# A change to a kernel

A Trainium2 kernel in raw Bass. Each change is traced through the code before it is run; then its result is given, and at the end why.

## The inputs

The reference program's inputs, by name, type and shape:

~~~text
x: float32 [16, 256, 256]
itok_B_0_6: int32 [16]
L0_cond_down_w: float32 [8, 256, 128]
L0_cond_down_b: float32 [8, 128]
L0_cond_up_w: float32 [8, 128, 256]
L0_cond_up_b: float32 [8, 256]
L0_cond_ln_g: float32 [8, 256]
L0_cond_ln_b: float32 [8, 256]
L0_ffn_gate_w: float32 [256, 8]
L0_ffn_gate_b: float32 [8]
L0_ffn_sh_w1: float32 [256, 1024]
L0_ffn_sh_b1: float32 [1024]
L0_ffn_sh_w2: float32 [1024, 256]
L0_ffn_sh_b2: float32 [256]
L0_ffn_ew1: float32 [8, 256, 1024]
L0_ffn_eb1: float32 [8, 1024]
L0_ffn_ew2: float32 [8, 1024, 256]
L0_ffn_eb2: float32 [8, 256]
~~~

## The kernel

This version passes the check below. Parts that the changes do not touch are left out, as marked.

~~~python
import itertools
from contextlib import ExitStack
import concourse.bass as bass
from concourse import mybir
F32 = mybir.dt.float32
F16 = mybir.dt.float16
BF16 = mybir.dt.bfloat16
I32 = mybir.dt.int32
U32 = mybir.dt.uint32
ALU = mybir.AluOpType
ACT = mybir.ActivationFunctionType
AX = mybir.AxisListType
B, S, D = 16, 256, 256
NE, I = 8, 1024
P = 128
NP = B // 2
TS = 256
NF = 2 * B * S // TS
NX = NF - 1 + NE
HS = TS // 2
CAP = B * S + TS
ROWS = NE * CAP + TS
RH = 2 * D + 8
RP = RH + 8
EXPMASK = 0x7F800000
TINY = 1e-30
NOWHERE = 1 << 20
NM = NE + 4
FIRST = -7
NS = 4 * NP
def base(p):
    return 7 * p // 2 + FIRST
def at(s, o):
    return [p for p in range(NP) if s - base(p) == o]
def then(s, o):
    return [p for p in range(NP) if s - base(p) == o + (p < NP - 2)]
UNITS = [(NE, 0), (NE, 1)] + [(r, m) for r in range(NE) for m in range(2)]
NU = len(UNITS)
EARLY = 4
PT = 2
PACE = 6
MIX = NF + 1 - (NX - NF)
TILE = list(range(MIX)) + [k for j in range(NX - NF) for k in ((NF + j, MIX + j) if j < NX - NF - 1 else (NF + j,))]
READ = MIX - (NX - MIX) - 1
DONE = 23
def blocks(n):
    return 2 if TILE[n] < NF else 1
def cell(k, n):
    return slice(k * NX + TILE[n], k * NX + TILE[n] + 1)
def upto(n):
    return sum(blocks(k) for k in range(n))
def seen(p, hi):
    return p + 1 + (p > 0 or hi == 4)
def turns(p):
    return 16 * 4 * len(range(p % 3 + (3 if p % 3 < PT else 0), p + 1, 3))
def late(n, c, d):
    return [u for u in range(EARLY, NU) if 4 * n + c - PACE * (u - EARLY) == d]
def adaln_moe(nc, x, xt, ids, wpack, vecs, gnb, gate_w, gate_b, w1, w2, b1, b2, out):
    ctx = ExitStack()
    with ctx:
        def sb(name, shape, dt):
            return ctx.enter_context(nc.sbuf_tensor(name, shape, dt))
        def sem(name):
            return ctx.enter_context(nc.semaphore(name))
        xs_d = nc.dram_tensor("xs_rows", (ROWS, RH // 2), I32, kind="Internal").ap()
        wreg = sb("wreg", [P, NE * 4096], F32)
        hf = sb("hf", [P, 4, 512], F32)
        hh = sb("hh", [P, 2, 4096], F16)
        hl = sb("hl", [P, 2, 4096], F16)
        stage = sb("stage", [P, 2, 2048], F32)
        xT16 = sb("xT16", [P, 3, 2048], F16)
        b2w = sb("b2w", [P, 2, 2, D], F32)
        b2t = sb("b2t", [P, 3, D], F32)
        b2s = sb("b2s", [P, D], F32)
# ... lines 75 to 81 left out
        xgm = sb("xgm", [P, 6, 2, 4], F32)
        wsel = sb("wsel", [P, 4, 3, 2], F32)
        etab = sb("etab", [1, 5 * NX + 2 * NE], I32)
        we = wreg[:, :].bitcast(F16)
        weu = we.rearrange("p (e m h n) -> p e m h n", e=NE, m=2, h=2)
        wsh = weu[:, NE - 1, :, :, :]
        def carve(first, end, *sizes):
            ends = list(itertools.accumulate(sizes, initial=first))
            assert ends[-1] <= end, (ends[-1], end)
            return [wreg[:, a:a + n] for a, n in zip(ends, sizes)]
        SLOT = [4096 * i for i in range(NE + 1)]
# ... lines 93 to 119 left out
        MQ = MQ_.rearrange("p (r i q e) -> p r i q e", r=2, q=2, e=NE)
        PQ = PQ_.rearrange("p (i q e) -> p i q e", q=2, e=NE)
# ... lines 122 to 125 left out
        zpad = zpad_.bitcast(F16).rearrange("p (j n) -> p j n", j=2)
        ltri = ltri_[0:1, :].rearrange("p (a b) -> p a b", b=NE)
        lw, eq = (a[0:1, :].rearrange("p (a b) -> p a b", b=NE) for a in (lw_, eq_))
        t3 = t3_[0:1, :].rearrange("p (k n) -> p k n", n=NX)
        ge = ge_[0:1, :].rearrange("p (a b) -> p a b", b=32)
        tg = tg_[0:1, :].rearrange("p (a b) -> p a b", b=NE)
        H = [ctx.enter_context(nc.psum_tensor(f"H{i}", [P, 512], F32)) for i in range(4)]
        Y = [ctx.enter_context(nc.psum_tensor(f"Y{i}", [P, 512], F32)) for i in range(2)]
        U = ctx.enter_context(nc.psum_tensor("U", [P, 512], F32))
        Z = ctx.enter_context(nc.psum_tensor("Z", [P, 512], F32))
        XS, XI, XM = sm[:, 0:1], sm[:, 1:2], sm[:, 2:3]
        HI_, TMP, WI, HB = sm[:, 3:4], sm[:, 4:5], sm[:, 5:6], sm[:, 6:7]
        XN, GM, TMP2 = sm[:, 7:8], sm[:, 8:9], sm[:, 9:10]
        small_max = sm[0:NM, 10:11]
        GS, GI, LS = sm[:, 11:12], sm[:, 14:15], sm[:, 15:16]
        M = H[3]
        LG = M[:, 0:64].rearrange("p (i n) -> p i n", i=4)
        RANK = M[:, 64:96].rearrange("p (i e) -> p i e", e=NE)
        COUNT = U[:, 0:NE]
        MX0 = H[2]
        def z_of(b):
            return (H[0] if b == 1 else Z)[:, 0:256]
        def u_of(b):
            return {1: H[1], 3: H[2]}.get(b, U)
        def tn_of(b):
            return Y[b % 2][:, :].rearrange("p (j n) -> p j n", j=2)
        def rows_of(b):
            return xT16[:, b // 2, b % 2 * 1024:b % 2 * 1024 + 1024].rearrange("p (j n) -> p j n", j=2)
        def bound(u):
            return {0: M, 1: Y[1], 3: Z}.get(u, U)[:, 0:P]
        def part(u):
            return sm[:, 16 + u % 2:17 + u % 2]
        def leading(ap):
            return ap.bitcast(BF16)[:, 1::2]
        def scale_of(u):
            return sm[:, 12 + u % 2:13 + u % 2]
        def unit_dst(u):
            rank, m = UNITS[u]
            return wsh[:, m, :, :] if rank == NE else weu[:, rank, m, :, :]
        def xT16_of(p):
            return xT16[:, p % 3, :].rearrange("p (i a t) -> p a i t", i=4, a=4)
        def xTe_of(n):
            return xT16[:, (0, 0, 2)[n % 3], (n % 3 == 1) * 1024:(n % 3 == 1) * 1024 + 1024].rearrange("p (a t) -> p a t", a=4)
        b2f = xT16[:, 1, 0:1024].bitcast(F32).rearrange("p (j d) -> p j d", j=2)
        hhw = hh[:, 1, 2048:3072].bitcast(F32).rearrange("p (j d) -> p j d", j=2)
        hlw = hl[:, 1, 2048:3072].bitcast(F32).rearrange("p (j d) -> p j d", j=2)
        def yo_of(n):
            return (hhw, hlw)[n % 2]
        def acc_of(b):
            return acc[:, b // 2 % 6, 2 * (b % 2):2 * (b % 2) + 2, :]
        def yb_of(b):
            return yb[:, b // 2 % 2, b % 2, :]
        def bc(ap, shape):
            return ap.broadcast_to(shape)
        d_small, d_ids, d_sc, d_add, d_pad = (sem("d_" + n) for n in ("small", "ids", "sc", "add", "pad"))
        d_b2s = sem("d_b2s")
        d_x = [sem(f"d_x{i}") for i in range(12)]
# ... lines 183 to 194 left out
        p_z, p_up, p_lg, p_rank, p_h, p_y = (sem("p_" + n) for n in ("z", "up", "lg", "rank", "h", "y"))
        pe_h, pe_y = sem("pe_h"), sem("pe_y")
        a_z, a_n, a_xh, a_ex, a_g, a_hh, a_sum, a_high = (sem("a_" + n) for n in ("z", "n", "xh", "ex", "g", "hh", "sum", "high"))
        ae_g, ae_prm, ae_b2 = sem("ae_g"), sem("ae_prm"), sem("ae_b2")
# ... lines 199 to 201 left out
        v_lo, v_acc, v_scale, v_low, v_ptab, v_etab, v_ord, v_tot = (sem("v_" + n) for n in ("lo", "acc", "scale", "low", "ptab", "etab", "ord", "tot"))
        ve_lo, v_yo, v_sel = (sem("v_" + n) for n in ("elo", "yo", "sel"))
        q_set, q_ident, q_tri, q_iota = (sem("q_" + n) for n in ("set", "ident", "tri", "iota"))
        q_xb, q_xn, q_acc, q_tok, q_b2 = (sem("q_" + n) for n in ("xb", "xn", "acc", "tok", "b2"))
        q_root, v_var, v_first, v_w1 = (sem(n) for n in ("q_root", "v_var", "v_first", "v_w1"))
        out_rows = out.rearrange("b s d -> (b s) d")
        def normed(eng, b):
            if b < 2:
                eng.wait_ge(v_first, b + 1)
            else:
                eng.wait_ge(q_xn, b - 1)
        def scattered(eng):
            for i in range(3):
                eng.wait_ge(d_row[i], 16 * 8 * len(range(i, NP, 3)))
        def stored(eng):
            for i in range(6):
                eng.wait_ge(d_out[i], 32 * len(range(i, NP, 6)))
        def stage_source(w, m, u):
            dst = stage[:, u % 2, :]
            if m == 0:
                return w.rearrange("a (k p) n -> p (a k) n", p=P), dst.rearrange("p (k n) -> p k n", k=2)
            return w.rearrange("a (k p) n -> p (a k) n", p=P), dst.rearrange("p (k n) -> p k n", k=8)
        def sync_program(sp):
            def load_x(b):
                if b >= 12:
                    sp.wait_ge(d_out[b // 2 % 6], 32)
                sp.dma_start(acc_of(b), x[b].rearrange("(j p) d -> p j d", p=P)).then_inc(d_x[b % 12], 16)
            def load_xT(b):
                if b >= 3:
                    sp.wait_ge(p_z, b - 2)
                sp.dma_start(xT[:, b % 3, :], xt[b].rearrange("p k n -> p (k n)")).then_inc(d_xT[b % 3], 16)
            def load_adapter(b):
                if b >= 3:
                    sp.wait_ge(p_up, b - 2)
                    sp.wait_ge(q_xb, b - 2)
                r = sp.value_load(idt[0:1, b:b + 1], min_val=0, max_val=NE - 1)
                sp.dma_start(wpk[:, b % 3, :], wpack[bass.ds(r, 1), :, :].rearrange("a p n -> p (a n)")).then_inc(d_wp[b % 3], 16)
                sp.dma_start(ups[:, b % 3, :], vecs[bass.ds(r, 1), 0:D].broadcast_to([P, D])).then_inc(d_up[b % 3], 16)
            def load_gb(b):
                if b >= 4:
                    normed(sp, b - 4)
                r = sp.value_load(idt[0:1, b:b + 1], min_val=0, max_val=NE - 1)
                sp.dma_start(gbs[:, b % 4, :, :].rearrange("p q d -> p (q d)"), vecs[bass.ds(r, 1), D:3 * D].broadcast_to([P, 2 * D])).then_inc(d_gb[b % 4], 16)
            def turn_rows(p):
                sp.wait_ge(v_xl, p + 1 - PT)
                if 3 <= p < 3 + PT:
                    sp.wait_ge(d_xr[p - 3], 16 * 4)
                if p >= 3:
                    sp.wait_ge(p_h, 8 * (p - 2))
                    sp.wait_ge(p_lg, p - 2)
                for i in range(4):
                    sp.dma_start_transpose(xT16_of(p)[:, :, i, :], xr[:, p % 3, i, 0:2 * D]).then_inc(d_tr[p % 3], 16)
            def rows_back(p):
                sp.wait_ge(v_xt, 2 * p + 2)
                for i in range(4):
                    sp.dma_start_transpose(xr[:, p, i, 0:2 * D].rearrange("p (a t) -> p a t", a=4), xT16[:, p, i * 4 * P:(i + 1) * 4 * P]).then_inc(d_xr[p], 16)
            def load_stage(u):
                rank, m = UNITS[u]
                if u == 2:
                    sp.wait_ge(v_ord, 1)
                sp.wait_ge(v_low, u - 1)
                e = sp.value_load(etab[0:1, 5 * NX + NE + rank:5 * NX + NE + rank + 1], min_val=0, max_val=NE - 1)
                src, dst = stage_source((w1, w2)[m][bass.ds(e, 1), :, :], m, u)
                sp.dma_start(dst, src).then_inc(d_st[u % 2], 16)
            def store_out(b):
                sp.wait_ge(v_acc, b + 1)
                sp.dma_start(out[b].rearrange("(j p) d -> p j d", p=P), acc_of(b)).then_inc(d_out[b // 2 % 6], 16)
            def pad(e):
                r = sp.value_load(etab[0:1, 5 * NX + e:5 * NX + e + 1], min_val=0, max_val=ROWS - TS)
                sp.dma_start(xs_d[bass.ds(r, TS), :].rearrange("(j p) n -> p j n", p=P), zpad[:, :, :].bitcast(I32)).then_inc(d_pad, 16)
            def load_rows(n):
# ... lines 273 to 275 left out
                if n < 3:
                    sp.wait_ge(p_h, 8 * (NP - 1))
                    sp.wait_ge(p_lg, NP - 1)
                else:
                    sp.wait_ge(pe_h, 4 * (n - 2))
                nr = blocks(n) * P
                r = sp.value_load(etab[0:1, cell(1, n)], min_val=0, max_val=ROWS - TS)
                sp.dma_start_transpose(xTe_of(n)[:, :, 0:nr], xs_d[bass.ds(r, nr), 0:D].bitcast(F16)).then_inc(d_xe[n % 3], 16)
                if n >= 6:
                    sp.wait_ge(d_add, 16 * upto(n - 5))
                sp.dma_start(xgm[:, n % 6, 0:blocks(n), :], xs_d[bass.ds(r, nr), D:RH // 2].bitcast(F32).rearrange("(j p) d -> p j d", p=P)).then_inc(d_me[n % 6], 16)
                if n >= 3:
                    sp.wait_ge(q_b2, upto(n - 2) + n - 2)
                e = sp.value_load(etab[0:1, cell(0, n)], min_val=0, max_val=NE - 1)
                sp.dma_start(b2t[:, n % 3, :], b2[bass.ds(e, 1), :].broadcast_to([P, D])).then_inc(d_b2[n % 3], 16)
# ... lines 291 to 314 left out
            for s in range(NS):
# ... lines 316 to 335 left out
                for p in at(s, 6):
                    if p >= PT:
                        turn_rows(p)
                if s >= 6 and s % 2 == 0:
                    store_out((s - 6) // 2)
                if s == 0:
# ... lines 342 to 352 left out
            for n in range(NX + 1):
                if n + 2 < NX:
                    load_rows(n + 2)
                for c in range(4):
                    for u in late(n, c, -8):
                        load_stage(u)
            sp.wait_ge(d_add, 16 * upto(NX))
        def gpsimd_program(pool):
            pool.memset(ident[:, :], 0.0).then_inc(q_set, 1)
# ... lines 362 to 370 left out
            def xb(b):
                pool.wait_ge(d_up[b % 3], 16 * (b // 3 + 1))
                pool.wait_ge(d_x[b % 12], 16 * (b // 12 + 1))
                if b >= 4:
                    pool.wait_ge(q_acc, b - 3)
                if b >= 4 + 2 * PT:
                    pool.wait_ge(v_xl, b // 2 - 1 - PT)
                    pool.wait_ge(a_xh, b // 2 - 1 - PT)
                elif b >= 4:
                    pool.wait_ge(p_tn, b - b % 2 - 2)
                pool.tensor_tensor(yb_of(b).rearrange("p (j d) -> p j d", j=2), acc_of(b),
                                   bc(ups[:, b % 3, :].unsqueeze(1), [P, 2, D]), ALU.add).then_inc(q_xb, 1)
            def root(p, lo=0, hi=4):
                pool.wait_ge(v_var, seen(p, hi))
                pool.tensor_tensor(rs[:, p % 2, 1, lo:hi], rs[:, p % 2, 0, lo:hi], half[:, lo:hi], ALU.pow).then_inc(q_root, 1)
            def rows(b):
                pool.wait_ge(v_t, b - 1)
                y = yb_of(b).rearrange("p (j d) -> p j d", j=2)
                pool.tensor_tensor(y, y, bc(gbs[:, b % 4, 1:2, :], [P, 2, D]), ALU.add).then_inc(q_xn, 1)
            def residual(b):
                normed(pool, b)
                pool.tensor_tensor(acc_of(b), acc_of(b), yb_of(b).rearrange("p (j d) -> p j d", j=2), ALU.add).then_inc(q_acc, 1)
            def tokens(p):
                if p >= 3:
                    pool.wait_ge(d_row[p % 3], 16 * 8 * (p // 3))
                pool.iota(xr[:, p % 3, :, 2 * D + 6:RH].bitcast(I32), pattern=[[P, 4], [0, 1]], base=512 * p, channel_multiplier=1).then_inc(q_tok, 1)
            def scatter(p, i):
                pool.wait_ge(v_pos, p + 1)
                pool.wait_ge(v_meta, p + 1)
                if p < PT:
                    pool.wait_ge(d_xr[p], 16 * 4)
                else:
                    pool.wait_ge(v_xl, p + 1 - PT)
                pool.wait_ge(q_tok, p + 1)
                for q in range(2):
                    pool.indirect_dma_start(xs_d, bass.IndirectOffsetOnAxis(pos[:, p % 3, i, q:q + 1], 0), xr[:, p % 3, i, 0:RH].bitcast(I32), None).then_inc(d_row[p % 3], 16)
# ... lines 407 to 411 left out
            xb(2)
            xb(3)
            residual(0)
            residual(1)
            tokens(0)
            root(1)
            for s in range(NS):
                for p in at(s, 3):
                    root(p)
                for p in at(s, 5):
                    rows(2 * p)
                    rows(2 * p + 1)
                for p in at(s, 0):
                    xb(2 * p)
                for p in at(s, 1):
                    xb(2 * p + 1)
                for p in at(s, 6):
                    residual(2 * p)
                    residual(2 * p + 1)
                    tokens(p)
                for p in range(NP):
                    for i in range(4):
                        if s == base(p) + (11 + i if p < NP - 2 else 10 + i // 2):
                            scatter(p, i)
            def weigh_bias(n):
                pool.wait_ge(v_sel, n + 1)
                pool.wait_ge(d_b2[n % 3], 16 * (n // 3 + 1))
                if n >= 2:
                    pool.wait_ge(v_yo, n - 1)
                for j in range(blocks(n)):
                    pool.tensor_scalar(b2w[:, n % 2, j, :], b2t[:, n % 3, :], wsel[:, n % 4, 0, j:j + 1], None, ALU.mult).then_inc(q_b2, 1)
                pool.wait_ge(q_b2, upto(n + 1) + n)
                pool.wait_ge(ae_b2, upto(n + 1))
                w = b2w[:, n % 2, 0:blocks(n), :]
                pool.tensor_tensor(w, w, b2f[:, 0:blocks(n), :], ALU.add).then_inc(q_b2, 1)
            def add_rows(n):
                pool.wait_ge(v_yo, n + 1)
                if n:
                    pool.wait_ge(d_add, 16 * upto(n))
                for j in range(blocks(n)):
                    pool.indirect_dma_start(out_rows, bass.IndirectOffsetOnAxis(xgm[:, n % 6, j, 3:4].bitcast(I32), 0), yo_of(n)[:, j, :],
                                            None, bounds_check=B * S - 1, oob_is_err=False, compute_op=ALU.add).then_inc(d_add, 16)
            weigh_bias(0)
            stored(pool)
            for n in range(1, NX):
                weigh_bias(n)
                add_rows(n - 1)
            add_rows(NX - 1)
        def scalar_program(act):
            def load_shared(m):
                src, dst = stage_source((w1, w2)[m][NE:NE + 1, :, :], m, m)
                act.dma_start(dst, src).then_inc(d_st[m], 16)
            load_shared(0)
            for dst, src in ((gnb_t[:, :], gnb.rearrange("t e (a c) -> (t e a) c", c=32)),
                             (b1t[:, :, :], b1),
                             (gw[:, :, :], gate_w.rearrange("(k p) e -> p k e", p=P)),
                             (gb[:, :], gate_b.rearrange("(a e) -> a e", a=1).broadcast_to([P, NE]))):
                act.dma_start(dst, src, allow_slow_non_contiguous=True).then_inc(d_small, 16)
            for b in range(2):
                act.dma_start(acc_of(b), x[b].rearrange("(j p) d -> p j d", p=P)).then_inc(d_x[b], 16)
            def relu(b):
                act.wait_ge(p_z, b + 1)
                if b >= 2:
                    act.wait_ge(p_up, b - 1)
                act.activation(zT[:, b % 2, :], z_of(b), ACT.Relu, bias=wpk[:, b % 3, 512:513]).then_inc(a_z, 1)
            def norm(p):
                act.wait_ge(v_rs, p)
                r = rs[:, p % 2, :, :]
                for i in range(4):
                    y = yb[:, p % 2, i // 2, i % 2 * D:(i % 2 + 1) * D]
                    act.activation(y, y, ACT.Identity, bias=r[:, 5, i:i + 1], scale=r[:, 4, i:i + 1]).then_inc(a_n, 1)
            def high_turned(b):
                act.wait_ge(p_tn, b + 1)
                act.wait_ge(v_xs, 1)
                act.activation(rows_of(b)[:, :, 0:D], tn_of(b), ACT.Copy, scale=XS).then_inc(a_xt, 1)
            def high_rows(p):
                normed(act, 2 * p + 1)
                act.wait_ge(v_xs, 1)
                if p >= 3:
                    act.wait_ge(d_row[p % 3], 16 * 8 * (p // 3))
                if p >= 3 + PT:
                    act.wait_ge(d_tr[p % 3], turns(p - 3))
                act.activation(xr[:, p % 3, :, 0:D], yb[:, p % 2, :, :].rearrange("p b (j d) -> p (b j) d", j=2), ACT.Copy, scale=XS).then_inc(a_xh, 1)
            def exps(p):
                act.wait_ge(v_sc, p + 1)
                act.activation(EX[:, p % 2, :, :], EX[:, p % 2, :, :], ACT.Exp).then_inc(a_ex, 1)
            def unit_out_free(u):
                rank, m = UNITS[u]
                if m == 0 and rank == 2:
                    act.wait_ge(v_xl, NP - PT)
                    act.wait_ge(q_acc, B)
# ... lines 503 to 505 left out
                    scattered(act)
                if m == 0 and rank == 4:
                    stored(act)
                if m == 0 and rank == NE - 1:
                    act.wait_ge(p_y, B)
            def unit_sums(u):
                unit_out_free(u)
                act.wait_ge(d_st[u % 2], 16 * (u // 2 + 1))
                if u == 2:
                    act.wait_ge(v_ord, 1)
                if u >= 2:
                    act.wait_ge(p_sum, u - 1)
                act.activation(unit_dst(u)[:, 0, :], stage[:, u % 2, :], ACT.Abs, accum_out=part(u)).then_inc(a_sum, 1)
                rank, m = UNITS[u]
                if m == 0 and rank < NE:
                    e = act.value_load(etab[0:1, 5 * NX + NE + rank:5 * NX + NE + rank + 1], min_val=0, max_val=NE - 1)
                    act.activation(prmr[:, rank, :], prm[:, bass.ds(e, 1), :].rearrange("p a n -> p (a n)"), ACT.Copy).then_inc(a_prm, 1)
            def unit_high(u):
                act.wait_ge(a_sum, u + 1)
                if u:
                    act.wait_ge(v_scale, u + 1)
                else:
                    act.wait_ge(v_w1, 1)
                act.activation(unit_dst(u)[:, 0, :], stage[:, u % 2, :], ACT.Copy, scale=scale_of(u)).then_inc(a_high, 1)
            def gelu(t, c):
                g = 8 * t + c
                pr = prm[:, NE, :]
                act.wait_ge(p_h, g + 1)
                act.wait_ge(v_scale, 1)
                if g >= 4:
                    act.wait_ge(v_lo, (g - 4) // 2 + 1)
                act.activation(hf[:, g % 4, :], H[g % 3][:, :], ACT.Gelu_apprx_tanh, bias=pr[:, c:c + 1], scale=pr[:, 8:9]).then_inc(a_g, 1)
            def high_h(t, q):
                pr = prm[:, NE, :]
                g = 8 * t + 2 * q
                act.wait_ge(a_g, g + 2)
                if t >= 2:
                    act.wait_ge(p_y, 2 * (t - 1))
                act.activation(hh[:, t % 2, q * 1024:(q + 1) * 1024], hf[:, g % 4:g % 4 + 2, :].rearrange("p a n -> p (a n)"), ACT.Copy, scale=pr[:, 9:10]).then_inc(a_hh, 1)
# ... lines 545 to 558 left out
                high_h(t, q)
                if s == 2:
                    high_turned(2)
                    high_turned(3)
                for p in at(s, 0):
                    relu(2 * p)
                for p in at(s, 1):
                    relu(2 * p + 1)
                for p in at(s, 5):
                    if p >= PT:
                        high_rows(p)
                for p in then(s, 8):
                    exps(p)
                for p in at(s, 4):
                    norm(p)
                if s == 1:
                    unit_high(1)
                if s == 28:
                    unit_high(2)
                if s == 29:
                    unit_high(3)
                if s == 27:
                    unit_sums(2)
                    unit_sums(3)
            def gelu_tile(n, c):
                pr = prme[:, n % 3, :]
                if c == 0:
                    if n >= 3:
                        act.wait_ge(v_yo, n - 2)
                    r = act.value_load(etab[0:1, cell(4, n)], min_val=0, max_val=NE - 1)
                    act.activation(pr[:, 0:12], prmr[:, bass.ds(r, 1), 0:12].rearrange("p a n -> p (a n)"), ACT.Copy).then_inc(ae_prm, 1)
                    act.wait_ge(ae_prm, n + 1)
                act.wait_ge(pe_h, 4 * n + c + 1)
                if n:
                    act.wait_ge(ve_lo, 4 * (n - 1) + c + 1)
                else:
                    act.wait_ge(v_lo, 4 * NP)
                w = blocks(n) * P
                for half in range(2):
                    ch = 2 * c + half
                    act.activation(hf[:, c, half * w:(half + 1) * w], H[c][:, half * w:(half + 1) * w],
                                   ACT.Gelu_apprx_tanh, bias=pr[:, ch:ch + 1], scale=pr[:, 8:9]).then_inc(ae_g, 1)
            def first_bias(n):
                act.wait_ge(v_sel, n + 1)
                if n:
                    act.wait_ge(q_b2, upto(n) + n)
                else:
                    act.wait_ge(d_b2s, 16)
                for j in range(blocks(n)):
                    act.activation(b2f[:, j, :], b2s[:, :], ACT.Copy, scale=wsel[:, n % 4, 2, j:j + 1]).then_inc(ae_b2, 1)
            for n in range(NX):
                for c in range(4):
                    gelu_tile(n, c)
                    if c == 2:
                        first_bias(n)
                    for u in late(n, c, 5):
                        unit_high(u)
                    for u in late(n, c, 0):
                        unit_sums(u)
        def vector_program(dve):
            own = itertools.count(1)
            def pow2(src, inverse, scale, tmp=TMP):
                dve.tensor_scalar(tmp.bitcast(I32), src.bitcast(I32), EXPMASK, None, ALU.bitwise_and).then_inc(v_own, 1)
                dve.wait_ge(v_own, next(own))
                dve.tensor_scalar(inverse, tmp, TINY, 2.0 ** -14, ALU.max, ALU.mult).then_inc(v_own, 1)
                dve.wait_ge(v_own, next(own))
                return dve.reciprocal(scale, inverse)
            def constants():
# ... lines 627 to 631 left out
                next(own)
                dve.tensor_scalar(r_kt[0:1, 0:NF], k_iota[0:1, 0:NF], float(TS), None, ALU.mult).then_inc(v_own, 1)
                next(own)
                dve.tensor_scalar(r_kt[0:1, NF:NX], k_iota[0:1, 0:NX - NF], float(HS), None, ALU.mult).then_inc(v_own, 1)
                dve.wait_ge(v_own, next(own))
                dve.tensor_tensor(ltri, bc(k_iota[0:1, 0:NE].unsqueeze(2), [1, NE, NE]), bc(k_iota[0:1, 0:NE].unsqueeze(1), [1, NE, NE]),
                                  ALU.is_ge).then_inc(v_const, 1)
            def first_scale():
                dve.wait_ge(p_sum, 1)
                dve.tensor_reduce(GM, bound(0), AX.X, ALU.max).then_inc(v_own, 1)
                dve.wait_ge(v_own, next(own))
                pow2(GM, WI, scale_of(0)).then_inc(v_w1, 1)
            def hidden_scale():
                pr = prm[:, NE, :]
                dve.tensor_scalar(pr[:, 8:9], WI, XI, None, ALU.mult).then_inc(v_own, 1)
                next(own)
                dve.tensor_scalar(HB, GM, XN, pr[:, 12:13], ALU.mult, ALU.add).then_inc(v_own, 1)
                dve.wait_ge(v_own, next(own))
                pow2(HB, HI_, pr[:, 9:10], TMP2).then_inc(v_scale, 1)
                dve.wait_ge(v_scale, 1)
            def unit_low(u):
                dve.wait_ge(a_high, u + 1)
                dve.scalar_tensor_tensor(unit_dst(u)[:, 1, :], stage[:, u % 2, :], scale_of(u), unit_dst(u)[:, 0, :],
                                         ALU.mult, ALU.subtract).then_inc(v_low, 1)
# ... lines 656 to 698 left out
            def gate_halves():
                pow2(mxa[:, NE + 3:NE + 4], GI, GS, TMP2).then_inc(v_own, 1)
                dve.wait_ge(v_own, next(own))
                dve.tensor_scalar(LS, GI, XI, None, ALU.mult).then_inc(v_own, 1)
                next(own)
                dve.tensor_scalar(gwh[:, :, 0:NE], gw[:, :, :], GS, None, ALU.mult).then_inc(v_own, 1)
                dve.wait_ge(v_own, next(own))
                dve.scalar_tensor_tensor(gwh[:, :, NE:2 * NE], gw[:, :, :], GS, gwh[:, :, 0:NE], ALU.mult, ALU.subtract).then_inc(v_gate, 1)
            def unit_scale(u):
                rank, m = UNITS[u]
                pr = prm[:, NE, :] if rank == NE else prmr[:, rank, :]
                dve.wait_ge(p_sum, u + 1)
                if rank < NE:
# ... lines 712 to 716 left out
                if m == 0:
# ... lines 718 to 721 left out
                    pow2(HB, HI_, pr[:, 9:10], TMP2).then_inc(v_scale, 1)
                else:
                    dve.tensor_scalar(pr[:, 10:11], WI, HI_, None, ALU.mult).then_inc(v_scale, 1)
                dve.wait_ge(v_scale, u + 1)
# ... lines 726 to 739 left out
            def variances(p, n, lo=0, hi=4):
                dve.wait_ge(v_own, n)
                dve.tensor_scalar(rs[:, p % 2, 0, lo:hi], mv[:, p % 2, lo:hi, 1], 1e-5, None, ALU.add).then_inc(v_var, 1)
            def newton(p, lo=0, hi=4):
                r = rs[:, p % 2, :, lo:hi]
                dve.wait_ge(q_root, seen(p, hi))
                dve.scalar_tensor_tensor(r[:, 2, :], r[:, 1, :], -0.5, r[:, 0, :], ALU.mult, ALU.mult).then_inc(v_own, 1)
                dve.wait_ge(v_own, next(own))
                dve.tensor_tensor(r[:, 3, :], r[:, 2, :], r[:, 1, :], ALU.mult).then_inc(v_own, 1)
                dve.wait_ge(v_own, next(own))
                dve.scalar_tensor_tensor(r[:, 4, :], r[:, 3, :], 1.5, r[:, 1, :], ALU.add, ALU.mult).then_inc(v_own, 1)
                dve.wait_ge(v_own, next(own))
            def roots(p):
                newton(p)
                r = rs[:, p % 2, :, :]
                dve.scalar_tensor_tensor(r[:, 5, :], mv[:, p % 2, :, 0], -1.0, r[:, 4, :], ALU.mult, ALU.mult).then_inc(v_rs, 1)
# ... lines 756 to 770 left out
            def low_turned(b):
                dve.wait_ge(a_xt, b + 1)
                xp = rows_of(b)
                dve.scalar_tensor_tensor(xp[:, :, D:2 * D], tn_of(b), XS, xp[:, :, 0:D], ALU.mult, ALU.subtract).then_inc(v_xt, 1)
            def gain(b):
                dve.wait_ge(a_n, 2 * b - 2)
                dve.wait_ge(d_gb[b % 4], 16 * (b // 4 + 1))
                y = yb_of(b).rearrange("p (j d) -> p j d", j=2)
                dve.tensor_tensor(y, y, bc(gbs[:, b % 4, 0:1, :], [P, 2, D]), ALU.mult).then_inc(v_t, 1)
            def low_rows(p):
                dve.wait_ge(a_xh, p + 1 - PT)
                dve.scalar_tensor_tensor(xr[:, p % 3, :, D:2 * D], yb[:, p % 2, :, :].rearrange("p b (j d) -> p (b j) d", j=2), XS,
                                         xr[:, p % 3, :, 0:D], ALU.mult, ALU.subtract).then_inc(v_xl, 1)
            def choose(p):
                r = p % 2
                L = Lg[:, r, :, :]
# ... lines 787 to 811 left out
            def place(p):
                r = p % 2
                dve.wait_ge(p_rank, p + 1)
                dve.tensor_tensor(PQ, MQ[:, r, :, :, :], bc(RANK.unsqueeze(2), [P, 4, 2, NE]), ALU.mult).then_inc(v_own, 1)
                dve.wait_ge(v_own, next(own))
                if p >= 3:
                    dve.wait_ge(d_row[p % 3], 16 * 8 * (p // 3))
                with nc.allow_low_precision("positions"):
                    dve.reduce_sum(pos[:, p % 3, :, :], PQ, AX.X).then_inc(v_pos, 1)
# ... lines 821 to 847 left out
            iot = k_iota[0:1, 0:NE]
            sq, sf, sh, sn = [1, NE, NE], [1, NF, NE], [1, NX - NF, NE], [1, NX, NE]
            def order():
                dve.wait_ge(p_cnt, 1)
# ... lines 852 to 875 left out
            def running(dst, src):
                dve.tensor_tensor(lw, ltri, bc(src.unsqueeze(1), sq), ALU.mult).then_inc(v_own, 1)
                dve.wait_ge(v_own, next(own))
                dve.reduce_sum(dst, lw, AX.X).then_inc(v_own, 1)
                dve.wait_ge(v_own, next(own))
            def tile_counts():
# ... lines 882 to 905 left out
                running(cm, od)
                dve.tensor_scalar(cm, cm, tot, float(NF), ALU.add, ALU.is_le).then_inc(v_own, 1)
                dve.wait_ge(v_own, next(own))
                dve.tensor_tensor(od, od, cm, ALU.mult).then_inc(v_own, 1)
# ... lines 910 to 912 left out
                running(cm, fz)
                dve.tensor_scalar(cf[:, 1:NE + 1], cm, float(NF), None, ALU.min).then_inc(v_own, 1)
                next(own)
                dve.scalar_tensor_tensor(dl, fz, -float(TS), bd, ALU.mult, ALU.add).then_inc(v_own, 1)
                dve.wait_ge(v_own, next(own))
            def tables():
                dve.tensor_tensor(tg[:, 0:NF, :], bc(k_iota[0:1, 0:NF].unsqueeze(2), sf), bc(cf[:, 1:NE + 1].unsqueeze(1), sf), ALU.is_ge).then_inc(v_own, 1)
                next(own)
                dve.tensor_tensor(fz, cf[:, 1:NE + 1], cf[:, 0:NE], ALU.subtract).then_inc(v_own, 1)
# ... lines 922 to 932 left out
                next(own)
                dve.tensor_tensor(tg[:, NF:NX, :], bc(k_iota[0:1, 0:NX - NF].unsqueeze(2), sh), bc(cm.unsqueeze(1), sh), ALU.is_ge).then_inc(v_own, 1)
                dve.wait_ge(v_own, next(own))
                dve.reduce_sum(t3[:, 0, :], tg, AX.X).then_inc(v_own, 1)
                dve.wait_ge(v_own, next(own))
                dve.tensor_tensor(tg[:, 0:NF, :], tg[:, 0:NF, :], bc(dl.unsqueeze(1), sf), ALU.mult).then_inc(v_own, 1)
                next(own)
                dve.tensor_tensor(tg[:, NF:NX, :], tg[:, NF:NX, :], bc(dg.unsqueeze(1), sh), ALU.mult).then_inc(v_own, 1)
                next(own)
                dve.tensor_scalar(etab[0:1, 4 * NX:5 * NX], t3[:, 0, :], float(NE - 1), None, ALU.min).then_inc(v_own, 1)
# ... lines 943 to 950 left out
                dve.wait_ge(v_own, next(own))
                dve.tensor_scalar(t3[:, 1, 0:NF], t3[:, 1, 0:NF], bs[:, 0:1], float(NE * CAP), ALU.add, ALU.min).then_inc(v_own, 1)
                next(own)
                dve.tensor_scalar(t3[:, 1, NF:NX], t3[:, 1, NF:NX], rz[:, 0:1], float(NE * CAP), ALU.add, ALU.min).then_inc(v_own, 1)
                next(own)
                dve.tensor_scalar(etab[0:1, 3 * NX:4 * NX], t3[:, 0, :], 4.0, None, ALU.add).then_inc(v_own, 1)
# ... lines 957 to 964 left out
            def low_h(t, q):
                pr = prm[:, NE, :]
                g = 8 * t + 2 * q
                dve.wait_ge(a_hh, 4 * t + q + 1)
                if t >= 2:
                    dve.wait_ge(p_y, 2 * (t - 1))
                dve.scalar_tensor_tensor(hl[:, t % 2, q * 1024:(q + 1) * 1024], hf[:, g % 4:g % 4 + 2, :].rearrange("p a n -> p (a n)"), pr[:, 9:10],
                                         hh[:, t % 2, q * 1024:(q + 1) * 1024], ALU.mult, ALU.subtract).then_inc(v_lo, 1)
            def shared_rows(b):
                pr = prm[:, NE, :]
                dve.wait_ge(p_y, b + 1)
                dve.wait_ge(q_acc, b + 1)
                a = acc_of(b).rearrange("p j d -> p (j d)")
                dve.scalar_tensor_tensor(a, Y[b % 2][:, :], pr[:, 10:11], a, ALU.mult, ALU.add).then_inc(v_acc, 1)
# ... lines 979 to 986 left out
            for s in range(NS):
# ... lines 988 to 992 left out
                if s == 26:
                    order()
                if s >= 6 and s % 2 == 0:
                    shared_rows((s - 6) // 2)
                for p in at(s, 6):
# ... lines 998 to 1003 left out
                    gain(2 * p + 1)
                for p in then(s, 10):
                    place(p)
                    weigh(p)
                for p in then(s, 8):
                    choose(p)
                if s == 1:
                    unit_scale(1)
                if s == 28:
                    unit_scale(2)
                low_h(t, q)
                if s == 2:
                    low_turned(2)
                    low_turned(3)
                    unit_low(1)
                if s == 27:
                    tile_counts()
                if s == 28:
                    unit_scale(3)
                    tables()
                    unit_low(2)
                if s == 29:
                    unit_low(3)
            def split_h(n, c):
                pr = prme[:, n % 3, :]
                w = blocks(n) * TS
                dst = slice(c * w, (c + 1) * w)
                if n >= 2:
                    dve.wait_ge(pe_y, n - 1)
                else:
                    dve.wait_ge(p_y, B - 2 + 2 * n)
                dve.wait_ge(ae_g, 8 * n + 2 * c + 2)
                dve.tensor_scalar(hh[:, n % 2, dst], hf[:, c, 0:w], pr[:, 9:10], None, ALU.mult).then_inc(v_own, 1)
                dve.wait_ge(v_own, next(own))
                dve.scalar_tensor_tensor(hl[:, n % 2, dst], hf[:, c, 0:w], pr[:, 9:10], hh[:, n % 2, dst],
                                         ALU.mult, ALU.subtract).then_inc(ve_lo, 1)
            def select(n):
                nb = blocks(n)
                pr, w, m = prme[:, n % 3, :], wsel[:, n % 4, :, 0:nb], xgm[:, n % 6, 0:nb, :]
                dve.wait_ge(d_me[n % 6], 16 * (n // 6 + 1))
                dve.wait_ge(ae_prm, n + 1)
                if n >= 4:
                    dve.wait_ge(q_b2, upto(n - 3) + n - 3)
                    dve.wait_ge(v_yo, n - 3)
                dve.tensor_scalar(w[:, 2, :], m[:, :, 2], pr[:, 11:12], None, ALU.is_equal).then_inc(v_own, 1)
                next(own)
                dve.scalar_tensor_tensor(w[:, 0, :], m[:, :, 2], pr[:, 11:12], m[:, :, 0], ALU.is_equal, ALU.mult).then_inc(v_own, 1)
                dve.wait_ge(v_own, next(own))
                dve.tensor_tensor(w[:, 0, :], w[:, 0, :], m[:, :, 1], ALU.add).then_inc(v_sel, 1)
                dve.wait_ge(v_sel, n + 1)
                dve.tensor_scalar(w[:, 1, :], w[:, 0, :], pr[:, 10:11], None, ALU.mult).then_inc(v_own, 1)
                dve.wait_ge(v_own, next(own))
            def evacuate(n):
                dve.wait_ge(pe_y, n + 1)
                dve.wait_ge(q_b2, upto(n + 1) + n + 1)
                if n >= 2:
                    dve.wait_ge(d_add, 16 * upto(n - 1))
                for j in range(blocks(n)):
                    t = dve.scalar_tensor_tensor(yo_of(n)[:, j, :], Y[n % 2][:, j * D:(j + 1) * D], wsel[:, n % 4, 1, j:j + 1],
                                                 b2w[:, n % 2, j, :], ALU.mult, ALU.add)
                t.then_inc(v_yo, 1)
            for n in range(NX + 1):
                if n < NX:
                    select(n)
                    for c in range(4):
                        split_h(n, c)
                        for u in late(n, c, 6):
                            unit_low(u)
                        for u in late(n, c, 4):
                            unit_scale(u)
                        if n == 0 and c == 0:
                            shared_rows(B - 3)
                        if n == 0 and c == 3:
                            shared_rows(B - 2)
                            shared_rows(B - 1)
                if n >= 1:
                    evacuate(n - 1)
        def tensor_program(pe):
            def unit_bound(u):
                pe.wait_ge(a_sum, u + 1)
                if u == 1:
                    pe.wait_ge(v_xt, 2)
                elif u == 3:
                    pe.wait_ge(a_z, B)
                elif u:
                    pe.wait_ge(v_scale, u)
                if u == 2:
                    pe.wait_ge(v_ord, 1)
                if u == 0:
                    pe.wait_ge(q_ident, 1)
                pe.matmul(bound(u), leading(part(u)).broadcast_to([P, P]), leading(ident[:, :]), start=True, stop=True).then_inc(p_sum, 1)
            def down(b):
                pe.wait_ge(d_wp[b % 3], 16 * (b // 3 + 1))
                pe.wait_ge(d_xT[b % 3], 16 * (b // 3 + 1))
                if b:
                    pe.wait_ge(a_z, b)
                for k in range(2):
                    t = pe.matmul(z_of(b), wpk[:, b % 3, k * P:(k + 1) * P], xT[:, b % 3, k * 256:(k + 1) * 256],
                                  start=k == 0, stop=k == 1)
                t.then_inc(p_z, 1)
            def up(b):
                pe.wait_ge(a_z, b + 1)
                if b == 3:
                    pe.wait_ge(v_xs, 1)
                elif b >= 2:
                    pe.wait_ge(v_y, b)
                for j in range(2):
                    t = pe.matmul(u_of(b)[:, j * D:(j + 1) * D], zT[:, b % 2, j * P:(j + 1) * P], wpk[:, b % 3, 256:512], start=True, stop=True)
                t.then_inc(p_up, 1)
            def turn(b):
                normed(pe, b)
                if b >= 2:
                    pe.wait_ge(v_xt, b - 1)
                if b == 3:
                    pe.wait_ge(v_scale, 2)
                for k in range(2):
                    for j in range(2):
                        t = pe.matmul(tn_of(b)[:, j, k * P:(k + 1) * P], yb_of(b)[:, j * D + k * P:j * D + (k + 1) * P], ident[:, :], start=True, stop=True)
                t.then_inc(p_tn, 1)
            def logits(p):
                if p < PT:
                    pe.wait_ge(v_xt, 2 * p + 2)
                else:
                    pe.wait_ge(d_tr[p % 3], turns(p))
                pe.wait_ge(v_gate, 1)
# ... lines 1129 to 1150 left out
            def total():
                pe.wait_ge(v_tot, NP)
                pe.wait_ge(v_y, B)
                pe.matmul(COUNT, ones[:, :], Mp[:, NP % 2, 7, :], start=True, stop=True).then_inc(p_cnt, 1)
            def gemm1(t, c):
                g = 8 * t + c
                if c == 0 and t < PT:
                    pe.wait_ge(v_xt, 2 * t + 2)
                elif c == 0:
# ... lines 1160 to 1171 left out
            def gemm2(t, j):
                pe.wait_ge(v_lo, 4 * t + 4)
                b = 2 * t + j // 2
                if j % 2 == 0 and b >= 2:
                    pe.wait_ge(v_acc, b - 1)
                if t == 0 and j == 0:
                    pe.wait_ge(v_low, 2)
                    pe.wait_ge(v_xt, 3)
                if t == 0 and j == 2:
                    pe.wait_ge(v_xt, 4)
                for c in range(8):
                    for n, (hx, h) in enumerate(((hh, 0), (hh, 1), (hl, 0))):
                        m = pe.matmul(Y[b % 2][:, j % 2 * D:(j % 2 + 1) * D], hx[:, t % 2, c * 512 + j * P:c * 512 + (j + 1) * P],
                                      wsh[:, 1, h, c * D:(c + 1) * D], start=c == 0 and n == 0, stop=c == 7 and n == 2)
                if j % 2:
                    m.then_inc(p_y, 1)
            def warm(n):
                for i in range(n):
                    pe.matmul(H[0][:, :], zpad[:, 0, 0:P], zpad[:, 0, 0:512], start=True, stop=True)
            def read_slot(n):
                return pe.value_load(etab[0:1, cell(2, n)], min_val=0, max_val=8192 * (NE - 1))
# ... lines 1193 to 1239 left out
                if s == 25:
                    total()
                if s == 30:
                    pe.wait_ge(v_etab, 1)
                    ready = pe.value_load(etab[0:1, 3 * NX:3 * NX + 1], min_val=4, max_val=2 * NE + 2)
                    slots = {0: read_slot(0)}
            def expert_gemm1(n, e):
                pe.wait_ge(d_xe[n % 3], 16 * (n // 3 + 1))
                xp = xTe_of(n)
                for c in range(4):
                    if n:
                        pe.wait_ge(ae_g, 8 * (n - 1) + 2 * c + 2)
                    else:
                        pe.wait_ge(a_g, 8 * NP)
                    w = blocks(n) * P
                    for half in range(2):
                        col = (2 * c + half) * P
                        for i, (k, h, a) in enumerate((k, h, a) for k in range(2) for h, a in ((0, 0), (0, 2), (1, 0))):
                            m = pe.matmul(H[c][:, half * w:(half + 1) * w], we[:, bass.ds(e + h * 2048 + k * 1024 + col, P)],
                                          xp[:, a + k, 0:w], start=i == 0, stop=i == 5)
                    m.then_inc(pe_h, 1)
                    if c == 1 and n + 1 < MIX:
                        slots[n + 1] = read_slot(n + 1)
                    for u in late(n, c, 4):
                        unit_bound(u)
            def expert_gemm2(n, e):
                pe.wait_ge(ve_lo, 4 * n + 4)
                if n >= 2:
                    pe.wait_ge(v_yo, n - 1)
                else:
                    pe.wait_ge(v_acc, B - 1 + n)
                w = blocks(n) * P
                k = n - READ + MIX
                for j in range(blocks(n)):
                    if j and MIX <= k < NX:
                        slots[k] = read_slot(k)
                    for c in range(8):
                        for i, (hx, h) in enumerate(((hh, 0), (hh, 1), (hl, 0))):
                            m = pe.matmul(Y[n % 2][:, j * D:(j + 1) * D], hx[:, n % 2, c * w + j * P:c * w + (j + 1) * P],
                                          we[:, bass.ds(e + 4096 + h * 2048 + c * D, D)], start=c == 0 and i == 0, stop=c == 7 and i == 2)
                m.then_inc(pe_y, 1)
            for n in range(NX + 1):
                if n < NX:
                    if n < DONE:
                        pe.wait_ge(v_low, ready)
                    elif n == DONE:
                        pe.wait_ge(v_low, NU)
                    expert_gemm1(n, slots[n])
                if n + 1 < DONE:
                    ready = pe.value_load(etab[0:1, cell(3, n + 1)], min_val=4, max_val=2 * NE + 2)
                if n == 0:
                    for j in range(4):
                        gemm2(NP - 1, j)
                else:
                    expert_gemm2(n - 1, slots[n - 1])
        block = ctx.enter_context(nc.Block())
        block.sync(sync_program)
        block.gpsimd(gpsimd_program)
        block.scalar(scalar_program)
        block.vector(vector_program)
        block.tensor(tensor_program)
def kernel(**inputs):
    import numpy as np
    import concourse.bacc as bacc
    from concourse.bass_utils import run_bass_kernel_spmd
    g = {k: np.ascontiguousarray(v) for k, v in inputs.items()}
    wd, wu = g["L0_cond_down_w"], g["L0_cond_up_w"]
    lay = {
        "x": g["x"],
# ... lines 1309 to 1322 left out
    for name, a in lay.items():
        arrays[f"in_{name}"] = np.ascontiguousarray(a)
        args.append(nc.dram_tensor(f"in_{name}", a.shape, mybir.dt.from_np(a.dtype), kind="ExternalInput").ap())
    args.append(nc.dram_tensor("out_y", (B, S, D), F32, kind="ExternalOutput").ap())
# ... lines 1327 to 1330 left out
~~~

## The check

Each version is built for the chip and then run in the instruction-level simulator with its race detector on. The run must end, and the outputs must be finite and agree with the reference within bounds. A version can fail by a data race, a semaphore race, a deadlock, NaN or inf, wrong values, a read of memory that it has not written, or a refusal by the build. The simulator fills memory that was never written with NaN and refuses most reads of bytes that still belong to an earlier tile.

## Change 1, to the kernel above

~~~diff
--- before.py
+++ after.py
@@ -39,8 +39,8 @@
 EARLY = 4
 PT = 2
 PACE = 6
-MIX = NF + 1 - (NX - NF)
-TILE = list(range(MIX)) + [k for j in range(NX - NF) for k in ((NF + j, MIX + j) if j < NX - NF - 1 else (NF + j,))]
+MIX = 2 * NF - NX
+TILE = list(range(MIX)) + [k for j in range(NX - NF) for k in (NF + j, MIX + j)]
 READ = MIX - (NX - MIX) - 1
 DONE = 23
 def blocks(n):
@@ -151,6 +151,8 @@
             return Y[b % 2][:, :].rearrange("p (j n) -> p j n", j=2)
         def rows_of(b):
             return xT16[:, b // 2, b % 2 * 1024:b % 2 * 1024 + 1024].rearrange("p (j n) -> p j n", j=2)
+        def out_of(n, j):
+            return (U, Z)[n % 2][:, 0:D] if j and n >= DONE else Y[n % 2][:, j * D:(j + 1) * D]
         def bound(u):
             return {0: M, 1: Y[1], 3: Z}.get(u, U)[:, 0:P]
         def part(u):
@@ -437,7 +439,7 @@
                 pool.wait_ge(v_sel, n + 1)
                 pool.wait_ge(d_b2[n % 3], 16 * (n // 3 + 1))
                 if n >= 2:
-                    pool.wait_ge(v_yo, n - 1)
+                    pool.wait_ge(v_yo, upto(n - 1))
                 for j in range(blocks(n)):
                     pool.tensor_scalar(b2w[:, n % 2, j, :], b2t[:, n % 3, :], wsel[:, n % 4, 0, j:j + 1], None, ALU.mult).then_inc(q_b2, 1)
                 pool.wait_ge(q_b2, upto(n + 1) + n)
@@ -445,10 +447,10 @@
                 w = b2w[:, n % 2, 0:blocks(n), :]
                 pool.tensor_tensor(w, w, b2f[:, 0:blocks(n), :], ALU.add).then_inc(q_b2, 1)
             def add_rows(n):
-                pool.wait_ge(v_yo, n + 1)
-                if n:
-                    pool.wait_ge(d_add, 16 * upto(n))
                 for j in range(blocks(n)):
+                    pool.wait_ge(v_yo, upto(n) + j + 1)
+                    if n and j == 0:
+                        pool.wait_ge(d_add, 16 * upto(n))
                     pool.indirect_dma_start(out_rows, bass.IndirectOffsetOnAxis(xgm[:, n % 6, j, 3:4].bitcast(I32), 0), yo_of(n)[:, j, :],
                                             None, bounds_check=B * S - 1, oob_is_err=False, compute_op=ALU.add).then_inc(d_add, 16)
             weigh_bias(0)
@@ -584,7 +586,7 @@
                 pr = prme[:, n % 3, :]
                 if c == 0:
                     if n >= 3:
-                        act.wait_ge(v_yo, n - 2)
+                        act.wait_ge(v_yo, upto(n - 2))
                     r = act.value_load(etab[0:1, cell(4, n)], min_val=0, max_val=NE - 1)
                     act.activation(pr[:, 0:12], prmr[:, bass.ds(r, 1), 0:12].rearrange("p a n -> p (a n)"), ACT.Copy).then_inc(ae_prm, 1)
                     act.wait_ge(ae_prm, n + 1)
@@ -1029,7 +1031,7 @@
                 w = blocks(n) * TS
                 dst = slice(c * w, (c + 1) * w)
                 if n >= 2:
-                    dve.wait_ge(pe_y, n - 1)
+                    dve.wait_ge(pe_y, upto(n - 1))
                 else:
                     dve.wait_ge(p_y, B - 2 + 2 * n)
                 dve.wait_ge(ae_g, 8 * n + 2 * c + 2)
@@ -1044,7 +1046,7 @@
                 dve.wait_ge(ae_prm, n + 1)
                 if n >= 4:
                     dve.wait_ge(q_b2, upto(n - 3) + n - 3)
-                    dve.wait_ge(v_yo, n - 3)
+                    dve.wait_ge(v_yo, upto(n - 3))
                 dve.tensor_scalar(w[:, 2, :], m[:, :, 2], pr[:, 11:12], None, ALU.is_equal).then_inc(v_own, 1)
                 next(own)
                 dve.scalar_tensor_tensor(w[:, 0, :], m[:, :, 2], pr[:, 11:12], m[:, :, 0], ALU.is_equal, ALU.mult).then_inc(v_own, 1)
@@ -1054,14 +1056,13 @@
                 dve.tensor_scalar(w[:, 1, :], w[:, 0, :], pr[:, 10:11], None, ALU.mult).then_inc(v_own, 1)
                 dve.wait_ge(v_own, next(own))
             def evacuate(n):
-                dve.wait_ge(pe_y, n + 1)
                 dve.wait_ge(q_b2, upto(n + 1) + n + 1)
                 if n >= 2:
                     dve.wait_ge(d_add, 16 * upto(n - 1))
                 for j in range(blocks(n)):
-                    t = dve.scalar_tensor_tensor(yo_of(n)[:, j, :], Y[n % 2][:, j * D:(j + 1) * D], wsel[:, n % 4, 1, j:j + 1],
-                                                 b2w[:, n % 2, j, :], ALU.mult, ALU.add)
-                t.then_inc(v_yo, 1)
+                    dve.wait_ge(pe_y, upto(n) + j + 1 if n >= DONE else upto(n + 1))
+                    dve.scalar_tensor_tensor(yo_of(n)[:, j, :], out_of(n, j), wsel[:, n % 4, 1, j:j + 1],
+                                             b2w[:, n % 2, j, :], ALU.mult, ALU.add).then_inc(v_yo, 1)
             for n in range(NX + 1):
                 if n < NX:
                     select(n)
@@ -1265,7 +1266,7 @@
             def expert_gemm2(n, e):
                 pe.wait_ge(ve_lo, 4 * n + 4)
                 if n >= 2:
-                    pe.wait_ge(v_yo, n - 1)
+                    pe.wait_ge(v_yo, upto(n - 1))
                 else:
                     pe.wait_ge(v_acc, B - 1 + n)
                 w = blocks(n) * P
@@ -1275,9 +1276,9 @@
                         slots[k] = read_slot(k)
                     for c in range(8):
                         for i, (hx, h) in enumerate(((hh, 0), (hh, 1), (hl, 0))):
-                            m = pe.matmul(Y[n % 2][:, j * D:(j + 1) * D], hx[:, n % 2, c * w + j * P:c * w + (j + 1) * P],
+                            m = pe.matmul(out_of(n, j), hx[:, n % 2, c * w + j * P:c * w + (j + 1) * P],
                                           we[:, bass.ds(e + 4096 + h * 2048 + c * D, D)], start=c == 0 and i == 0, stop=c == 7 and i == 2)
-                m.then_inc(pe_y, 1)
+                    m.then_inc(pe_y, 1)
             for n in range(NX + 1):
                 if n < NX:
                     if n < DONE:
~~~

### Trace

**Step 1, the diff in order.**
- `MIX`, `TILE`: the order of expert tiles changes; this touches `blocks`, `cell`, `upto`, `READ` and the slot reads.
- `out_of(n, j)`: new; from tile 23 on, the second block goes to PSUM bank U or Z instead of Y.
- `weigh_bias`, `gelu_tile`, `select`, `expert_gemm2`: `v_yo` thresholds become block counts.
- `add_rows`: the `v_yo` wait moves inside the block loop; the `d_add` wait happens at j = 0.
- `split_h`: the `pe_y` threshold becomes a block count.
- `evacuate`: per-block `pe_y` wait, `out_of` as input, `v_yo` once per block.
- `expert_gemm2`: writes `out_of`; `pe_y` once per block.

**Step 2, the tile list.** NF = 2·16·256/256 = 32, NX = 39, NX − NF = 7. The old MIX was 26; the new one is 64 − 39 = 25. TILE is 0..24, then (32,25), (33,26), ..., (38,31): 25 + 14 = 39 entries, each id once. So `blocks(n)` is 2 for n < 25, 1 for odd n from 25 to 37, 2 for even n from 26 to 38. `upto(25)` = 50 and `upto(39)` = 71. The tables are indexed by tile id through `cell`, so only the visiting order changes. Tiles finish by accumulating into `out_rows`, and `add_rows` waits for all earlier tiles, so order does not change which rows are added.

**Step 3, slot reads on TensorE.** Is every `slots[n]` set before use? `c == 1 and n + 1 < MIX` gives slots 1..24. READ = 25 − 14 − 1 = 10, so `k = n - READ + MIX` = n + 15. The read needs j = 1 and 25 ≤ k < 39, so n = 10..23, all two-block tiles. k runs 25..38. `slots[25]` is read in loop trip 11, long before `expert_gemm1(25)`; `slots[38]` in trip 24. Live slots peak at 23, 24 and 25..38, that is 16 against 15 before. One more register is a small growth, and no printed line gives a limit.

The `ready` loads use n + 1 < 23, where TILE is still the identity.

**Step 4, producer counts.** In `expert_gemm2` the line `m.then_inc(pe_y, 1)` now stands inside `for j`, after all 24 matmuls of the block. After tile n, `pe_y` = `upto(n+1)`: tile 0 gives 2, tile 22 gives 46, tile 25 gives 51, tile 38 gives 71. `evacuate` has `.then_inc(v_yo, 1)` in its block loop, with the same totals. TensorE alone raises `pe_y`, and the Trainium skill's PSUM page says MATMULs start and complete in program order. VectorE alone raises `v_yo`, through a strict FIFO. No other engine can meet these waits.

**Step 5, consumers, each with its old meaning.**
- `weigh_bias`: old n − 1 meant tiles 0..n−2; `upto(n-1)` is the same set.
- `gelu_tile`: n − 2 against `upto(n-2)`: tiles 0..n−3, whose `prme[n % 3]` is being replaced.
- `select`: tiles 0..n−4, for `wsel[n % 4]`.
- `expert_gemm2`: tiles 0..n−2, for Y[n % 2].
- `split_h`: `pe_y` ≥ `upto(n-1)`, products 0..n−2, the last readers of `hh[n % 2]`.

No printed wait on `v_yo` or `pe_y` keeps an old threshold. `load_rows` prints waits on `p_h`, `p_lg`, `pe_h`, `d_add` and `q_b2` only; its lines 273 to 275 are left out.

**Step 6, evacuation waits.** The removed `pe_y, n + 1` wait is replaced inside the loop. For n = 5: both blocks wait for `upto(6)` = 12, so both halves of Y[1] are done before VectorE reads that bank. For n = 23: block 0 waits for 47, block 1 for 48. For n = 25: the one block waits for 51. For n = 38: 70 and 71. The wait precedes each read.

**Step 7, bank conflicts from tile 23 on.** Can VectorE read a bank while TensorE writes it? For n = 23, block 0 is read from Y[1] while block 1 is written to Z. For n = 24 the pair is Y[0] and U. Odd n ≥ 25 have only Y[1]; even n ≥ 26 use Y[0] and U. While tile 24's U is read, TensorE may go on to tile 25 in Y[1]. Tile 26 then reuses Y[0] and U, but waits for `v_yo` ≥ `upto(25)` = 50, so both blocks of tile 24 have been read. Each block is its own `start` group, and nothing interleaves groups within a bank. The bank hazard is closed by that wait.

**Step 8, earlier users of U and Z.** `bound(u)` puts late units in U. The last is u = 17: 4n + c − 78 = 4 gives n = 20, c = 2. VectorE reads it in `unit_scale(17)` at the same trip, and `unit_low(17)` follows at n = 21, c = 0, making `v_low` 18. TensorE waits `v_low, NU` = 18 at n = 23 before `expert_gemm1(23)`, so before it writes Z or U in trip 24. Z's earlier users are `z_of`, read by ScalarE and covered by `a_z, B` at `unit_bound(3)`, and `bound(3)`, read by VectorE before the same `v_low` count. COUNT in U is read in `order()` at s = 26, earlier on VectorE. `unit_scale`, `order` and `logits` are partly left out; any VectorE read there precedes `unit_low(17)`.

**Step 9, adds to the output.** `add_rows(n)` at j = 0 waits for `upto(n)` + 1, then 16·`upto(n)` on `d_add`; at j = 1 for `upto(n)` + 2. The first DMA may read `yo_of(n)[:, 0, :]` while VectorE writes `[:, 1, :]`: disjoint 256-column halves. The next writer, `evacuate(n+2)`, waits for 16·`upto(n+1)`, covering both DMAs of tile n. Every `d_add` threshold is a whole-tile total, and a new tile's DMA starts only after all earlier ones landed, so no partial count can stand in for another.

The yo buffers occupy columns 2048:3072 of slot 1 in `hh` and `hl`. Is that still clear of `split_h`? Its widest writes end at 4·512 = 2048. Yes.

**Step 10, a cycle?** In trip n, VectorE does `select(n)`, `split_h(n)`, `evacuate(n-1)`. `split_h(38)` needs `pe_y` 69 from product 36, done in TensorE's trip 37. That product needs evacuations 0..34, done by VectorE's trip 35. `evacuate(37)` needs `weigh_bias(37)` and adds 0..35; GpSimd reaches these before `weigh_bias(38)` and `add_rows(37)`. SyncE's final wait is 16·71, and 71 DMAs are issued. No wait points forward.

**Step 11, operand legality.** `out_of` returns [128, 256] F32 in one bank. VectorE still takes one PSUM tensor input beside `b2w` in SBUF. U and Z are existing tensors, so no space is added.

**Step 12, weighing.** No fault was followed to a failure. The riskiest new access is the write of U and Z from tile 23, closed by `pe.wait_ge(v_low, NU)` for earlier users and by `pe.wait_ge(v_yo, upto(n - 1))` for reuse. The remaining doubt lies in left-out lines. The forecast is a pass.

Verdict before the run: it passes the check (chance of passing: 91 in 100).

### Result

The version passed the check. It also gave the right result on a Trainium2 chip.

## Why change 1 passed

A near version failed with a data race:

~~~text
PsumBankConflict: PSUM bank conflict (core 0): DVE READ(Y0) and the earlier PE WRITE(Y0) both use PSUM bank 4, partitions 0-31, and nothing orders them: the earlier instruction is PE instruction #1580 and engine DVE is only synchronized with PE instructions through #1556.
Prior Instruction I-11034 :  PE Matmult out=[dt.float32@Y0_set+256:[[512, 128], [1, 256]]] in=[dt.float16@wreg_set:R[PE_tmp_11000][[65536, 128], [1, 256]], dt.float16@hl_set+1920:[[8192, 128], [1, 128]]] start_tensor_calc=False stop_tensor_calc=True tile_size=(128, 128) tile_position=(0, 0)  update:S[pe_y]++1
[cut]
~~~

From that version to this one:

~~~diff
--- before.py
+++ after.py
@@ -152,4 +152,6 @@
         def rows_of(b):
             return xT16[:, b // 2, b % 2 * 1024:b % 2 * 1024 + 1024].rearrange("p (j n) -> p j n", j=2)
+        def out_of(n, j):
+            return (U, Z)[n % 2][:, 0:D] if j and n >= DONE else Y[n % 2][:, j * D:(j + 1) * D]
         def bound(u):
             return {0: M, 1: Y[1], 3: Z}.get(u, U)[:, 0:P]
@@ -1059,6 +1061,6 @@
                     dve.wait_ge(d_add, 16 * upto(n - 1))
                 for j in range(blocks(n)):
-                    dve.wait_ge(pe_y, upto(n) + j + 1)
-                    dve.scalar_tensor_tensor(yo_of(n)[:, j, :], Y[n % 2][:, j * D:(j + 1) * D], wsel[:, n % 4, 1, j:j + 1],
+                    dve.wait_ge(pe_y, upto(n) + j + 1 if n >= DONE else upto(n + 1))
+                    dve.scalar_tensor_tensor(yo_of(n)[:, j, :], out_of(n, j), wsel[:, n % 4, 1, j:j + 1],
                                              b2w[:, n % 2, j, :], ALU.mult, ALU.add).then_inc(v_yo, 1)
             for n in range(NX + 1):
@@ -1275,5 +1277,5 @@
                     for c in range(8):
                         for i, (hx, h) in enumerate(((hh, 0), (hh, 1), (hl, 0))):
-                            m = pe.matmul(Y[n % 2][:, j * D:(j + 1) * D], hx[:, n % 2, c * w + j * P:c * w + (j + 1) * P],
+                            m = pe.matmul(out_of(n, j), hx[:, n % 2, c * w + j * P:c * w + (j + 1) * P],
                                           we[:, bass.ds(e + 4096 + h * 2048 + c * D, D)], start=c == 0 and i == 0, stop=c == 7 and i == 2)
                     m.then_inc(pe_y, 1)
~~~

The easiest place to break is the now per-block handover between TensorE and VectorE, because both halves of `Y[n % 2]` are one 2 KiB bank. If VectorE reads block 0 once that block alone is counted, TensorE may still be writing block 1 into the same bank.

The near version did that. It waited on `upto(n) + j + 1` for every tile and kept both blocks in Y. The message pairs a DVE read of Y0 with a PE write at `Y0_set+256`, which is block 1's half. The operand `hl_set+1920` is 7·256 + 128, so the write is block 1's last chunk, with `update:S[pe_y]++1`. DVE was ordered only through #1556, and #1580 is 24 later, the 24 matmuls of one block.

This version closes it in two ways. Below `DONE` the wait is `upto(n + 1)`, so both blocks are finished before either is read. From `DONE` on, `out_of` sends block 1 to U or Z, so the early read of block 0 meets a different bank.

The deciding rule is in the message and on the Trainium skill's PSUM page: two engines in one bank and quadrant collide even on disjoint columns, unless ordered. That page measured the collision on the chip; no chip run of the near version is shown.

The trace in hindsight. The forecast was right. Step 6, with step 7, decided it: tile 5 waits for 12 before either half of Y[1] is read, and tile 23 splits into Y[1] and Z.

Step 10 is false in one number: "`split_h(38)` needs `pe_y` 69". Its wait is `upto(37)` = 50 + 18 = 68, and 69 is `upto(38)`. The step's argument rests on product 36 and stands.

Step 8 leaned on partly left-out `unit_scale`, `order` and `logits`, and passed over `u_of` as an earlier user of U. The printed `pe.wait_ge(v_y, B)` in `total` appears to cover that one. Its "in trip 24" fits Z alone: block 1 of tile 24, the first to go to U, is written in trip 25, so the ordering it claims still holds. The passing run leaves no race reported there, nor any shortage of registers for the 16 live slots of step 3.

To carry over. When a completion count is split from per tile to per block, check whether the blocks share a PSUM bank and quadrant: if they do, a consumer released by the first block must be ordered against the later block's writes, for example by waiting for the whole bank, or the later block must go elsewhere, as here to another bank that its earlier users have left.
